# A change to a kernel

A Trainium2 kernel in raw Bass. Each change is traced through the code before it is run; then its result is given, and at the end why.

## The inputs

From the reference program:

~~~python
kernel_name = 'mk_gnn_preln_d4_gnn_r8_e872c0'
~~~

The reference program's inputs, by name, type and shape:

~~~text
x: float32 [12500, 64]
src: int32 [400000]
dst: int32 [400000]
edge_attr_32: float32 [400000, 32]
L0_gnn_W1: float32 [128, 64]
L0_gnn_b1: float32 [64]
L0_gnn_W2: float32 [64, 64]
L0_gnn_b2: float32 [64]
L1_gnn_W1_l: float32 [64, 128]
L1_gnn_b1: float32 [128]
L1_gnn_W1_r: float32 [64, 128]
L1_gnn_W2_l: float32 [128, 64]
L1_gnn_b2: float32 [64]
L1_gnn_W2_r: float32 [128, 64]
L2_gnn_W1: float32 [96, 128]
L2_gnn_b1: float32 [128]
L2_gnn_W2: float32 [128, 64]
L2_gnn_b2: float32 [64]
L2_gnn_W3: float32 [128, 128]
L2_gnn_b3: float32 [128]
L2_gnn_W4: float32 [128, 64]
L2_gnn_b4: float32 [64]
~~~

## The kernel

This version passes the check below. Parts that the changes do not touch are left out, as marked.

~~~python
import numpy as np
import concourse.bass as bass
from concourse import mybir
from contextlib import ExitStack
F32 = mybir.dt.float32
BF16 = mybir.dt.bfloat16
I32 = mybir.dt.int32
I16 = mybir.dt.int16
U8 = mybir.dt.uint8
F16 = mybir.dt.float16
ALU = mybir.AluOpType
ACT = mybir.ActivationFunctionType
AX = mybir.AxisListType.X
PART = 128
NODES, D = 12500, 64
EDGES, DE = 400000, 32
HID = 128
TILES = EDGES // PART
# ... lines 19 to 21 left out
SLOT = 4
SLOTS = 4
UNROLL = SLOT * SLOTS
ITERS = -(-(TILES + BLOCKS - 1) // UNROLL)
STEPS = ITERS * UNROLL
# ... lines 27 to 29 left out
MAP_CHUNKS = MAPPED // PART
STEP_COLS = MAPPED + UNROLL
# ... lines 32 to 48 left out
GROUPS = (ITERS * SLOTS + SLOTS) * SLOT_G
# ... lines 50 to 66 left out
ADJ_BLOCKS = ITERS * SLOTS * SLOT_G * GROUP // PART
# ... lines 68 to 71 left out
def gnn_kernel(nc, A, out):
    ctx = ExitStack()
    with ctx:
# ... lines 75 to 80 left out
        def S(name):
            if name not in sems:
                sems[name] = ctx.enter_context(nc.semaphore(name))
            return sems[name]
# ... lines 85 to 88 left out
        scan_table = dram("scan_table", (ITERS * SLOTS // 2, PART, 2 * SLOT * D))
# ... lines 90 to 92 left out
        r_table = dram("r_table", (NODES_PAD, HID))
# ... lines 94 to 105 left out
        tile_row = sb("tile_row", [1, STEP_COLS], I16)
# ... lines 107 to 118 left out
        rows = sb("rows", [PART, SLOTS, SLOT, HID])
# ... lines 120 to 123 left out
        w1_cat = sb("w1_cat", [2 * D, HID])
        w2_cat = sb("w2_cat", [HID, 2 * D])
        b1_col = sb("b1_col", [HID, 1])
        b2_row = sb("b2_row", [PART, D])
        w_r = sb("w_r", [D + 1, HID])
        w_e = sb("w_e", [SLOT * DE, HID])
        w_agg = sb("w_agg", [HID, D])
        b_agg = sb("b_agg", [D + 1, D])
        w3_h = sb("w3_h", [D + 1, HID])
        w_fold = sb("w_fold", [HID, HID])
        w3_a = sb("w3_a", [D, HID])
        b3_col = sb("b3_col", [HID, 1])
        w4 = sb("w4", [HID, D])
# ... lines 137 to 144 left out
        rows0 = rows[:, :, :, :].rearrange("p s k f -> p (s k f)").rearrange("p (n k f) -> p n k f", n=DEPTH, f=D)
        ps = ctx.enter_context(nc.psum_tensor("ps", [PART, 8, 512], F32))
# ... lines 147 to 150 left out
        def code_bufs(a):
# ... lines 152 to 154 left out
            return dict(hot=codes[:, 0:GROUP_CHUNKS * PART], low=codes[:, GROUP_CHUNKS * PART:2 * GROUP_CHUNKS * PART],
# ... lines 156 to 161 left out
        def adj_bufs(a):
            return dict(oh_hot=a("oh_hot", [PART, 2, SLOT_G, HOT], BF16), oh_low=a("oh_low", [PART, 2, SLOT_G, PART], BF16))
        def prep_bufs(a):
# ... lines 165 to 167 left out
            halves = big[:, 0:MAP_CHUNKS * PART].bitcast(I16).rearrange("p (k c e) -> p k c e", k=2, e=PART)
            return dict(ends=big[:, 0:2 * TILES].bitcast(I32).rearrange("p (k t) -> p k t", k=2), st_idx=a("st_idx", [PART, 2, MAP_CHUNKS], I16),
# ... lines 170 to 178 left out
                        foldT=a("foldT", [D, PART + D + 1]), rel16=halves[:, 0, :, :], mask16=halves[:, 1, :, :].bitcast(BF16),
# ... lines 180 to 182 left out
        def l0_bufs(a):
            part = PARTS_G * (PART + BLOCKS)
            return dict(hc=a("hc0", [PART, 2, CH, D]), qst=a("qst", [PART, 2, CH, D]), pres=a("pres", [PART, CH, D]),
                        hT=big[0:D + 1, part:part + 2 * CH_N].rearrange("p (b f) -> p b f", b=2))
        def ring_bufs(a):
            return dict(adj=a("ring", [PART, 4, HALF_B, PART], BF16))
        def l0_loop_bufs(a):
            pairs = lambda n, bufs: big[:, n * PAIRS_E:(n + bufs) * PAIRS_E].rearrange("p (b e) -> p b e", b=bufs)
            rel = a("rel_row", [PART, 2, 2, SLOT_E], I16)
            over = rel[:, :, :, :].rearrange("p b n e -> p (b n e)")[:, 0:2 * CH * D].bitcast(F32)
            return dict(rel=rel, mask=a("mask_row", [PART, DEPTH, PAIRS_E], BF16), over=over.rearrange("p (g f) -> p g f", f=D),
                        ohT=a("ohT", [PART, 2, SLOT_E], BF16), carry=a("carry", [PART, D]),
                        joined=pairs(0, 2), pre=pairs(2, 2), scan=pairs(4, 2), scanT=pairs(6, SLOTS))
        def sum_bufs(a):
            return dict(oh=a("oh_sum", [PART, SLOTS, SLOT, PART]))
        def l1_bufs(a):
            return dict(cat=a("cat1", [PART, CH, 2 * D]), catT=a("catT", [PART, CH_N]), h1T=a("h1T", [PART, CH_N]),
                        zst=a("zst", [PART, CH, D]), spare=a("zspare", [PART, CH, D]))
        rows_w = rows[:, :, :, :].rearrange("p s k f -> p (s k f)")
        PAIR = dict(cat=rows_w[:, 0:2 * PART].rearrange("p (b f) -> p b f", b=2), catT=rows_w[:, 2 * PART:4 * PART],
                    h1T=rows_w[:, 4 * PART:6 * PART], sums=rows_w[:, 6 * PART:6 * PART + 2 * (D + 1)].rearrange("p (b f) -> p b f", b=2),
                    inv=rows_w[:, 7 * PART + 16:7 * PART + 18],
                    spare=rows_w[:, 8 * PART:8 * PART + CH * D].rearrange("p (g f) -> p g f", f=D), z=squares)
        TURN = dict(hc=rows_w[:, 0:PART].rearrange("p (b f) -> p b f", b=2), hT=rows_w[0:D + 1, PART:3 * PART],
                    rst=rows_w[:, 3 * PART:5 * PART].rearrange("p (b f) -> p b f", b=2),
                    sums=rows_w[:, 5 * PART:6 * PART].rearrange("p (b f) -> p b f", b=2),
                    cen=rows_w[:, 6 * PART:7 * PART].rearrange("p (b f) -> p b f", b=2),
                    squares=rows_w[:, 12 * PART:13 * PART].rearrange("p (b f) -> p b f", b=2),
                    norm=rows_w[:, 13 * PART:13 * PART + 8].rearrange("p (k b) -> p k b", b=2))
        def l2_pre_bufs(a):
# ... lines 213 to 219 stand in the diff
                        spare=a("pieces_spare", [PART, CH, D]), norm=a("norm", [PART, 2, 4, CH]))
        with ExitStack() as l0_stack:
            kept = lambda name, shape, dt=F32: sb(name, shape, dt, l0_stack)
            GRP = code_bufs(kept)
            MP, L0 = stage(lambda a: (prep_bufs(a), l0_bufs(a)))
            ADJ = adj_bufs(kept)
            L0E = stage(l0_loop_bufs)
        SUM, L1, L2R, RING = (stage(m) for m in (sum_bufs, l1_bufs, l2_pre_bufs, ring_bufs))
        L2E, L2P = stage(lambda a: (l2_loop_bufs(a), l2_post_bufs(a)))
        L3 = dict(sums=rows[:, 0, 0, :].rearrange("p (b f) -> p b f", b=2))
        def bad_groups(eng):
            eng.wait_ge(S("bad_known"), 1)
            _, (bad,) = nc.values_load_multi_w_load_instructions(bad_row[0:1, 0:1], engines=[eng.engine], min_val=0,
                                                                 max_val=GROUPS)
            return bad
        block = ctx.enter_context(nc.Block())
        NORMS = ("l0", "l1a", "l2", "l3")
        DENSE = {"l1a": 0, "l1b": 1, "l3": 2}
        def finish(sp):
            sp.wait_ge(S("result"), 1)
            sp.dma_start(out[0:(BLOCKS - 1) * PART, :].rearrange(blocked, p=PART), x_sb[:, 0:BLOCKS - 1, :]
# ... lines 241 to 244 left out
        def _(sp):
            sp.dma_start(MP["ends"][:, :, :], A["tile_ends"].unsqueeze(0).to_broadcast([PART, 2, TILES])).then_inc(S("ends_spread"), 16)
            sp.dma_start(MP["first"][:, :], A["grains"]).then_inc(S("grains_loaded"), 16)
            sp.dma_start(x_sb[:, 0:BLOCKS - 1, :],
                         A["x"][0:(BLOCKS - 1) * PART, :].rearrange(blocked, p=PART)).then_inc(S("x_loaded"), 16)
            sp.wait_ge(S("x_zeroed"), 1)
            sp.dma_start(x_sb[0:LAST_ROWS, BLOCKS - 1, :], A["x"][(BLOCKS - 1) * PART:, :]).then_inc(S("x_loaded"), 16)
            for name, dst_ap in (("L1_gnn_W1_l", w1_cat[0:D, :]),
                                 ("L1_gnn_W1_r", w1_cat[D:2 * D, :]), ("L1_gnn_W2_l", w2_cat[:, 0:D]),
                                 ("L1_gnn_W2_r", w2_cat[:, D:2 * D]), ("L2_gnn_W2", w_agg[:, :]), ("L2_gnn_W4", w4[:, :])):
                sp.dma_start(dst_ap, A[name]).then_inc(S("weights"), 16)
            row = lambda name: A[name].rearrange("(o f) -> o f", o=1)
            column = lambda name: A[name].rearrange("(f o) -> f o", o=1)
            W1 = A["L0_gnn_W1"]
# ... lines 259 to 263 left out
            sp.dma_start(w_r[0:D, :], A["L2_gnn_W1"][0:D, :]).then_inc(S("weights"), 16)
            sp.dma_start(w_r[D:D + 1, :], row("L2_gnn_b1")).then_inc(S("weights"), 16)
            for k in range(SLOT):
                sp.dma_start(w_e[k * DE:(k + 1) * DE, :], A["L2_gnn_W1"][D:D + DE, :]).then_inc(S("weights"), 16)
            sp.dma_start(w3_h[0:D, :], A["L2_gnn_W3"][0:D, :]).then_inc(S("weights"), 16)
            sp.dma_start(w3_a[:, :], A["L2_gnn_W3"][D:2 * D, :]).then_inc(S("weights"), 16)
# ... lines 270 to 274 left out
            for h in range(2):
                sp.dma_start(w_msg[h * D:(h + 1) * D, h * D:(h + 1) * D], A["L0_gnn_W2"]).then_inc(S("weights"), 16)
            sp.wait_ge(S("steps_mapped"), 1)
            sp.dma_start(step_rows[0:1, :], tile_row[:, 0:MAPPED]).then_inc(S("steps_stored"), 16)
# ... lines 279 to 282 left out
            with sp.Fori(0, CHUNKS // 2) as i:
# ... lines 284 to 296 left out
            def node_rows(n, b):
                if not isinstance(n, int) or n >= SLOTS:
# ... lines 299 to 302 left out
            def mask_rows(g, q):
                if not isinstance(g, int) or g >= 2:
                    sp.wait_ge(S("l0_scan"), g * SLOTS - SLOTS)
                streams = step_mask[bass.ds(g * UNROLL, UNROLL), :].rearrange("(n h j) e -> h n j e", n=SLOTS, h=2)
# ... lines 307 to 327 left out
            def slot_ahead(b, s, stores=True):
                n = b * DEPTH + (AHEAD + s)
                place = AHEAD + s
                if s % 2 == 0 and (not isinstance(n, int) or n < ITERS * SLOTS + 2):
                    node_rows(n, place // 2 % 2)
                g = b * 2 + (1 + s // SLOTS)
                if s % SLOTS == 0 and (not isinstance(g, int) or g < ITERS):
# ... lines 335 to 338 left out
                if s % 2 and (not isinstance(m, int) or 0 <= m < ITERS * SLOTS):
# ... lines 340 to 342 left out
            with sp.Fori(1, ADJ_BLOCKS - 1) as b:
                for s in range(DEPTH):
                    slot_ahead(b, s)
            for s in range(ITERS * SLOTS + SCAN_LAG - (ADJ_BLOCKS - 1) * DEPTH - AHEAD):
                slot_ahead(ADJ_BLOCKS - 1, s)
            for b in range(2):
                sp.wait_ge(S(f"scan_stored{b}"), 16 * ITERS)
# ... lines 350 to 355 left out
            sp.dma_start(x_sb[:, 0:BLOCKS - 1, :],
                         A["x"][0:(BLOCKS - 1) * PART, :].rearrange(blocked, p=PART)).then_inc(S("x_loaded"), 16)
            sp.wait_ge(S("x_zeroed"), 2)
            sp.dma_start(x_sb[0:LAST_ROWS, BLOCKS - 1, :], A["x"][(BLOCKS - 1) * PART:, :]).then_inc(S("x_loaded"), 16)
            def adjacency_blocks(layer):
# ... lines 361 to 365 left out
                                 adjacency[k % 2][bass.ds(b + k // 2, 1), :, :].rearrange("o p f -> (o p) f")
                                 ).then_inc(S(f"adj_half{k}"), 16)
                for k in range(4):
                    half(0, k, layer != "l1b")
                with sp.Fori(1, HALF_B) as i:
                    for k in range(4):
                        half(i * 2, k, False)
            bad = bad_groups(sp)
            sp.wait_ge(S("sum_nodes"), 1)
            with sp.If(bad == 0):
                adjacency_blocks("l1a")
                adjacency_blocks("l1b")
            with sp.Else():
                sp.dma_start(h1_table.rearrange(blocked, p=PART), h_sb[:, :, :]).then_inc(S("sum_table"), 16)
                with sp.Fori(0, CHUNKS) as c:
                    sp.wait_ge(S("z_staged"), c + 1)
                    sp.dma_start(z_table[bass.ds(c * CH_N, CH_N), :].rearrange(blocked, p=PART), L1["zst"][:, :, :]
                                 ).then_inc(S("z_stored"), 16)
                sp.wait_ge(S("z_stored"), 16 * CHUNKS)
                with sp.Fori(0, CHUNKS) as c:
                    sp.wait_ge(S("r_staged"), c + 1)
                    sp.dma_start(r_table[bass.ds(c * CH_N, CH_N), :].rearrange(blocked, p=PART), L2R["rst"][:, :, :]
# ... lines 388 to 393 stand in the diff
            with sp.Else():
                sp.dma_start(h3_table.rearrange(blocked, p=PART), h_sb[:, :, :]).then_inc(S("sum_table"), 16)
                finish(sp)
        @block.gpsimd
        def _(pool):
            nc.gpsimd.memset(x_sb[:, BLOCKS - 1, :], 0.0).then_inc(S("x_zeroed"), 1)
            nc.gpsimd.iota(iota_f[:, :], [[1, PART]], base=0, channel_multiplier=0,
                           allow_small_or_imprecise_dtypes=True).then_inc(S("iotas"), 1)
            nc.gpsimd.iota(iota_p[:, :], [[0, 1]], base=0, channel_multiplier=1,
                           allow_small_or_imprecise_dtypes=True).then_inc(S("iotas"), 1)
            nc.gpsimd.iota(iota_hot[:, :], [[CODE, BLOCKS], [1, GROUP]], base=0, channel_multiplier=0,
                           allow_small_or_imprecise_dtypes=True).then_inc(S("iotas"), 1)
            pool.wait_ge(S("map_idx"), 1)
            for c in range(MAP_CHUNKS):
                nc.gpsimd.indirect_dma_start(out=GRP["got"][:, c, :], out_offset=None, in_=A["tile_table"],
                                             in_offset=bass.IndirectOffsetOnAxis(MP["cur"][:, c:c + 1], 0)).then_inc(S("map_got"), 16)
            def gathers0():
                with pool.Fori(0, ADJ_BLOCKS) as b:
                    for s in range(DEPTH):
                        pool.wait_ge(S("l0_idx"), b * DEPTH + (s + 1))
                        pool.sem_inc(S("pool_begun"), 1)
                        if s == 0:
                            nc.gpsimd.indirect_dma_start(out=GRP["near_got"][:, :], out_offset=None, in_=A["dst"].rearrange("(t e) -> t e", e=GRAINS),
# ... lines 417 to 422 left out
            def gathers(layer, table, width, turn=0):
                ready = turn * (ITERS + 1) * SLOTS
                with pool.Fori(0, ITERS) as i:
                    for s in range(SLOTS):
                        pool.wait_ge(S(f"{layer}_idx"), i * SLOTS + (ready + s + 1))
                        pool.sem_inc(S("pool_begun"), 1)
                        for k in range(SLOT):
                            nc.gpsimd.indirect_dma_start(
                                out=rows[:, s, k, 0:width], out_offset=None, in_=table,
# ... lines 432 to 434 left out
            for t in range(GROUP_BATCHES):
                if t >= BATCH:
                    pool.wait_ge(S("group_rows"), t - BATCH + 1)
                for c in range(t * BATCH, min((t + 1) * BATCH, REAL_CHUNKS)):
                    nc.gpsimd.indirect_dma_start(out=MP["win"][:, c, :, :].rearrange("p k e -> p (k e)"), out_offset=None, in_=A["windows"],
# ... lines 440 to 444 left out
            for b in range(2):
                pool.wait_ge(S(f"scan_stored{b}"), 16 * ITERS)
# ... lines 447 to 462 left out
            pool.wait_ge(S("r_ready"), 2)
            gathers("l2", r_table, HID)
# ... lines 465 to 468 left out
        def _(act):
            def indices(layer, i, s):
                nc.scalar.copy(idx[:, s, :], src_st[:, bass.ds(i * UNROLL + s * SLOT, SLOT)]).then_inc(S(f"{layer}_idx"), 1)
# ... lines 472 to 477 left out
            def q_chunk(c, b):
# ... lines 479 to 481 left out
                if not isinstance(c, int):
# ... lines 483 to 487 left out
            with act.Fori(1, CHUNKS // 2) as i:
# ... lines 489 to 491 left out
            for part in (slice(0, MAP_FIRST), slice(MAP_FIRST, MAP_CHUNKS)):
                sources = GRP["got"][:, part, 0:PART]
                nc.scalar.copy(sources.bitcast(F32), sources).then_inc(S("map_src"), 1)
            for t in range(MAP_BATCHES):
                act.wait_ge(S("map_turned"), t + 1)
                width = min(BATCH, MAP_CHUNKS - t * BATCH) * PART
                cols = slice(t * BATCH * PART, t * BATCH * PART + width)
                nc.scalar.copy(src_st[:, cols], ps[:, 2 * (t % 2), 0:width])
                nc.scalar.copy(rel_st[:, cols], ps[:, 2 * (t % 2) + 1, 0:width]).then_inc(S("map_done"), 1)
            for t in range(GROUP_BATCHES):
                act.wait_ge(S("group_turned"), t + 1)
                width = min(BATCH, REAL_CHUNKS - t * BATCH) * PART
                cols = slice(t * BATCH * PART, t * BATCH * PART + width)
# ... lines 505 to 512 left out
            def relu0(m, s):
                act.wait_ge(S("l0_preT"), m + 1)
                if not isinstance(m, int) or m >= 2:
                    act.wait_ge(S("l0_msg"), m - 1)
                nc.scalar.activation(L0E["pre"][:, s % 2, :], ps[:, 1, 0:PAIRS_E], ACT.Relu).then_inc(S("l0_relu"), 1)
            def turned0(m, s, done):
                act.wait_ge(S("l0_turn"), m + 1)
                if not isinstance(m, int) or m >= SLOTS:
                    act.wait_ge(S(f"scan_stored{s // 2 % 2}"), done * 16)
                nc.scalar.copy(L0E["scanT"][:, s % SLOTS, :], ps[:, 1, PAIRS_E:]).then_inc(S("l0_turned"), 1)
            def slot0(b, s):
# ... lines 524 to 529 left out
                if not isinstance(n, int) or n >= 2:
                    turned0(n - 2, (s - 2) % SLOTS, b * 2 + (s - 2) // SLOTS)
            def indices0(b, s):
                if s == 0:
                    if not isinstance(b, int) or b:
# ... lines 535 to 543 left out
            with act.Fori(2, ADJ_BLOCKS) as b:
# ... lines 545 to 547 left out
            for m in range(ITERS * SLOTS - 2, ITERS * SLOTS):
                turned0(m, m % SLOTS, m // SLOTS)
            def sums(layer):
                used = DENSE[layer] * ITERS * SLOTS
                for s in range(SLOTS):
                    indices("sum", 0, s)
                with act.Fori(0, ITERS) as i:
# ... lines 555 to 557 left out
            def source_pair(m):
# ... lines 559 to 564 left out
                if not isinstance(m, int):
                    act.wait_ge(S("r_stored"), m * 16)
                nc.scalar.copy(TURN["rst"], ps[:, 3, 0:2 * HID].rearrange("p (b f) -> p b f", b=2)).then_inc(S("r_staged"), 1)
# ... lines 568 to 572 left out
            with act.If(bad == 0):
                with act.Fori(0, HALF_B) as m:
# ... lines 575 to 579 left out
                with act.Fori(1, HALF_B) as m:
                    source_pair(m)
                act.wait_ge(S("r_stored"), 16 * HALF_B)
                act.sem_inc(S("r_ready"), 1)
            with act.Else():
                sums("l1a")
                with act.Fori(0, CHUNKS) as c:
                    act.wait_ge(S("l1_cat"), c + 1)
                    nc.scalar.copy(L1["catT"][:, :], ps[:, 0:2, :].rearrange("p b f -> p (b f)")[:, 0:CH_N]).then_inc(S("l1_catT"), 1)
                    act.wait_ge(S("l1_hid"), c + 1)
                    for b in range(2):
                        ins = nc.scalar.activation(L1["h1T"][:, b * CH_N // 2:(b + 1) * CH_N // 2], ps[:, 2 + b, 0:CH_N // 2],
                                                   ACT.Relu, bias=b1_col[:, :])
                    ins.then_inc(S("l1_h1T"), 1)
                    act.wait_ge(S("l1_zy"), c + 1)
                    nc.scalar.copy(L1["zst"][:, :, :], ps[:, 4:6, :].rearrange("p b (g f) -> p (b g) f", f=2 * D)[:, 0:CH, 0:D]
                                   ).then_inc(S("z_staged"), 1)
                    act.wait_ge(S("z_stored"), c * 16 + 16)
                sums("l1b")
                standard_deviation("l2")
                with act.Fori(0, CHUNKS) as c:
                    act.wait_ge(S("l2_hT"), c + 1)
                    nc.scalar.copy(L2R["hT"][0:D, :], ps[0:D, 0:2, :].rearrange("p b f -> p (b f)")[:, 0:CH_N]).then_inc(S("l2_hT_out"), 1)
                    act.wait_ge(S("l2_r"), c + 1)
                    nc.scalar.copy(L2R["rst"][:, :, :], ps[:, 2:4, :].rearrange("p b (g f) -> p (b g) f", f=HID)[:, 0:CH, :]
                                   ).then_inc(S("r_staged"), 1)
                    act.wait_ge(S("r_stored"), c * 16 + 16)
            def attributes(i, s):
                _, tiles = nc.values_load_multi_w_load_instructions(
                    tile_row[:, bass.ds(i * UNROLL + s * SLOT, SLOT)], engines=[act.engine], min_val=0, max_val=TILES - 1,
                    skip_runtime_bounds_check_because="tile_row is clamped to TILES - 1 when it is made")
                for k in range(SLOT):
                    nc.scalar.dma_start(L2E["ea"][k * DE:(k + 1) * DE, s, :], A["edge_attr_T"][bass.ds(tiles[k], 1), :, :]
# ... lines 613 to 633 stand in the diff
                act.wait_ge(S("l3_variance"), n + 1)
                nc.scalar.activation(L2P["norm"][:, n % 2, 2, :], L2P["norm"][:, n % 2, 1, :], ACT.Sqrt, bias=eps_t[:, :],
                                     scale=1.0 / D).then_inc(S("l3_deviation"), 1)
            for n in range(CHUNKS):
                act.wait_ge(S("l2_mT"), n + 1)
                nc.scalar.copy(L2P["mT"][:, :], ps[:, 0:2, :].rearrange("p b f -> p (b f)")[:, 0:CH_N])
                nc.scalar.copy(L2P["hT"][:, :], ps[0:D + 1, 2:4, :].rearrange("p b f -> p (b f)")[:, 0:CH_N]).then_inc(S("l2_mT_out"), 1)
                act.wait_ge(S("l2_g"), n + 1)
                nc.scalar.activation(L2P["gT"][:, :].rearrange("p (b f) -> p b f", b=2), ps[:, 4:6, 0:CH_N // 2], ACT.Relu,
                                     bias=b3_col[:, :]).then_inc(S("l2_gT"), 1)
                if n >= 2:
                    deviation3(n - 2)
            for n in range(CHUNKS - 2, CHUNKS):
                deviation3(n)
            with act.If(bad == 0):
                with act.Fori(0, HALF_B - 1) as i:
                    act.wait_ge(S("l3_x"), i + 1)
                    nc.scalar.dma_start(out[bass.ds(i * (2 * PART), 2 * PART), :].rearrange(blocked, p=PART),
                                        x_sb[:, bass.ds(i * 2, 2), :]).then_inc(S("out_stored"), 16)
                act.wait_ge(S("l3_x"), HALF_B)
                nc.scalar.dma_start(out[(BLOCKS - 2) * PART:(BLOCKS - 1) * PART, :], x_sb[:, BLOCKS - 2, :]).then_inc(S("out_stored"), 16)
                nc.scalar.dma_start(out[(BLOCKS - 1) * PART:, :], x_sb[0:LAST_ROWS, BLOCKS - 1, :]).then_inc(S("out_stored"), 16)
# ... lines 656 to 659 left out
        def _(dve):
# ... lines 661 to 699 left out
            link(vec.tensor_scalar(junk[:, 0:TILES], MP["ends"][:, 0, :], MP["cols"][:, 1:2], 0.0, ALU.is_lt, ALU.add,
                                   accum_out=MP["cols"][:, 2:3]))
            link(vec.tensor_scalar(junk[:, TILES:2 * TILES], MP["ends"][:, 1, :], MP["cols"][:, 0:1], 0.0, ALU.is_lt, ALU.add,
# ... lines 703 to 715 left out
            for m in range(MAP_MMS):
                cols = slice(m * MAP_COLS, (m + 1) * MAP_COLS)
                dve.wait_ge(S("steps_summed"), m + 1)
                link(vec.tensor_tensor(junk[0:1, 0:MAP_COLS], ps[0:1, 2 * (m % 2), 0:MAP_COLS], iota_v[0:1, cols], ALU.add))
                vec.tensor_scalar(tile_row[:, cols], junk[0:1, 0:MAP_COLS], float(TILES - 1), None, ALU.min)
# ... lines 721 to 751 left out
            def blocks_of(i, s):
                _, got = nc.values_load_multi_w_load_instructions(
                    block_row[:, bass.ds(i * UNROLL + s * SLOT, SLOT)], engines=[dve.engine], min_val=0, max_val=BLOCKS,
                    skip_runtime_bounds_check_because="block_row is clamped to BLOCKS when it is made")
                return got
            def one_hot(out_ap, source, i, s):
                for k in range(SLOT):
                    ins = vec.tensor_scalar(out_ap[:, k, :], iota_f[:, :], source[:, bass.ds(i * UNROLL + s * SLOT + k, 1)],
                                            None, ALU.is_equal)
                return ins
            def add_up(layer, width, i, s, bank, m):
                got = blocks_of(i, s)
                for k in range(SLOT):
                    target = acc(width)[:, bass.ds(got[k], 1), :].rearrange("p o f -> p (o f)")
                    vec.tensor_tensor(target, target, bank[:, k * width:(k + 1) * width], ALU.add).then_inc(S(f"{layer}_added"), 1)
                    dve.wait_ge(S(f"{layer}_added"), m * SLOT + k + 1)
# ... lines 768 to 776 left out
            def q_ahead(c, b):
                if not isinstance(c, int) or c >= 2:
# ... lines 779 to 801 left out
            with dve.Fori(1, CHUNKS // 2) as i:
# ... lines 803 to 809 left out
            link(vec.tensor_tensor_scan(MP["before"][:, 1:], MP["ones"][:, 0:BLOCKS], ps[:, 6, 0:BLOCKS], 0.0, ALU.mult, ALU.add))
# ... lines 811 to 818 left out
            for part in (slice(0, MAP_FIRST), slice(MAP_FIRST, MAP_CHUNKS)):
# ... lines 820 to 828 left out
            for t in range(GROUP_BATCHES):
                count = min(BATCH, REAL_CHUNKS - t * BATCH)
                chunks = slice(t * BATCH, t * BATCH + count)
# ... lines 832 to 846 left out
                if t == 2:
                    dve.wait_ge(S("folded"), 2)
                    vec.tensor_copy(w_fold[:, :], ps[:, 0, 0:HID])
                    link(vec.tensor_tensor(w3_h[:, :], w3_h[:, :], ps[0:D + 1, 0, HID:2 * HID], ALU.add))
# ... lines 851 to 859 left out
            def ohT0(n, s, i):
                dve.wait_ge(S(f"l0_rel{s // 2}"), i * 16 + 16)
                if not isinstance(n, int) or n >= 2:
                    dve.wait_ge(S("l0_pre"), n - 1)
                vec.tensor_scalar(L0E["ohT"][:, s % 2, :], L0E["rel"][:, s // 2, s % 2, :], iota_p[:, :], None, ALU.is_equal).then_inc(S("l0_ohT"), 1)
            def join0(n, s, b):
                dve.wait_ge(S(f"l0_rows{s}"), b * (16 * SLOT) + 16 * SLOT)
                dve.wait_ge(S("l0_pre"), n + 1)
                if not isinstance(n, int) or n >= 2:
                    dve.wait_ge(S("l0_preT"), n - 1)
                vec.tensor_tensor(L0E["joined"][:, s % 2, :].rearrange("p (j h f) -> p h j f", j=SLOT // 2, h=2),
                                  ps[:, 0, 0:SLOT * D].rearrange("p (h j f) -> p h j f", h=2, f=D),
                                  rows0[:, s, :, :].rearrange("p (h j) f -> p h j f", h=2), ALU.add).then_inc(S("l0_joined"), 1)
            def scan0(m, s, b):
                dve.wait_ge(S("l0_msg"), m + 1)
                dve.wait_ge(S(f"l0_mask{s // SLOTS}"), b * 32 + 32)
                if not isinstance(m, int) or m >= 2:
                    dve.wait_ge(S("l0_turn"), m - 1)
                if not isinstance(m, int) or m >= 1:
# ... lines 879 to 886 left out
            def low0(b, s):
                n1 = b * DEPTH + s + 1
                if not isinstance(n1, int) or n1 >= 2:
# ... lines 890 to 893 left out
            def slot0(b, s):
# ... lines 895 to 898 left out
                if not isinstance(m, int) or m >= 0:
# ... lines 900 to 909 left out
            with dve.Fori(1, ADJ_BLOCKS - 1) as b:
# ... lines 911 to 947 left out
            with dve.Fori(ADJ_BLOCKS - 1, ADJ_BLOCKS) as b:
                for s in range(DEPTH):
                    slot0(b, s)
            scan0(ITERS * SLOTS - 1, DEPTH - 1, ADJ_BLOCKS - 1)
# ... lines 952 to 973 left out
            with dve.Fori(0, CHUNKS // 2) as i:
                for b in range(2):
                    add_maxima(i * 2 + b, b, i)
            def sums(layer, width):
                done = DENSE[layer] * ITERS * SLOTS
                clear("sum", width, DENSE[layer])
                for s in range(SLOTS):
                    one_hot(SUM["oh"][:, s, :, :], rel_st, 0, s).then_inc(S("sum_oh"), 1)
                with dve.Fori(0, ITERS) as i:
                    for s in range(SLOTS):
                        dve.wait_ge(S("sum_sum"), i * SLOTS + (done + s + 1))
                        add_up("sum", width, i, s, ps[:, s, :], i * SLOTS + (done + s))
                        one_hot(SUM["oh"][:, s, :, :], rel_st, i + 1, s).then_inc(S("sum_oh"), 1)
# ... lines 987 to 996 left out
            def block_sums(layer, width):
                with dve.Fori(0, HALF_B) as i:
# ... lines 999 to 1010 left out
            pieces_of(D + 1, slice(0, BLOCKS), h_sb[:, :, :], squares, 0)
            link(vec.memset(rows[:, :, :, D:D + 1], 1.0))
            dve.sem_inc(S("sum_nodes"), 1)
            def node_pair(i):
                pair = bass.ds(i * 2, 2)
                if not isinstance(i, int):
# ... lines 1017 to 1069 left out
            with dve.If(bad == 0):
                node_pair(0)
                with dve.Fori(1, HALF_B) as i:
# ... lines 1073 to 1076 left out
                with dve.Fori(0, CHUNKS) as c:
# ... lines 1078 to 1081 left out
                with dve.Fori(1, HALF_B) as i:
                    update_pair(i)
                dve.sem_inc(S("r_ready"), 1)
            with dve.Else():
# ... lines 1086 to 1092 left out
                with dve.Fori(0, CHUNKS) as c:
# ... lines 1094 to 1111 left out
                        lambda: vec.tensor_reduce(small[:, 0, :], x_sb[:, :, :], AX, ALU.add),
                        lambda: vec.tensor_scalar(small[:, 0, :], small[:, 0, :], 1.0 / D, None, ALU.mult),
                        lambda: vec.tensor_tensor(h_sb[:, :, :], x_sb[:, :, :], mean, ALU.subtract),
                        lambda: vec.tensor_tensor(squares, h_sb[:, :, :], h_sb[:, :, :], ALU.mult))):
                    step().then_inc(S("l2_pair"), 1)
                    dve.wait_ge(S("l2_pair"), k + 1)
                vec.tensor_reduce(small[:, 1, :], squares, AX, ALU.add).then_inc(S("variance"), 1)
                dve.wait_ge(S("deviation"), NORMS.index("l2") + 1)
                dve.sem_inc(S("dve_begun"), 1)
                vec.reciprocal(small[:, 3, :], small[:, 2, :]).then_inc(S("l2_pair"), 1)
                dve.wait_ge(S("l2_pair"), 8)
                normed(h_sb[:, :, :], 0, BLOCKS).then_inc(S("l2_pair"), 1)
                vec.memset(L2R["hT"][D:D + 1, :], 1.0)
                dve.wait_ge(S("l2_pair"), 9)
                with dve.Fori(0, CHUNKS) as c:
                    vec.tensor_copy(L2R["hc"][:, :, :], h_sb[:, bass.ds(c * CH, CH), :]).then_inc(S("l2_h"), 1)
                    dve.wait_ge(S("l2_hT"), c + 1)
                dve.sem_inc(S("r_ready"), 1)
            clear("l2", HID)
            dve.wait_ge(S("r_ready"), 2)
            for s in range(SLOTS):
                one_hot(L2E["oh"][:, s, :, :], rel_st, 0, s).then_inc(S("l2_oh"), 1)
# ... lines 1134 to 1156 stand in the diff
                if n >= 2:
                    dve.wait_ge(S("l2_mT"), n - 1)
                vec.tensor_tensor(L2P["m"][:, n % 2, :, :], acc(HID)[:, g, :], broadcast(deg_inv[:, g], [PART, CH, HID]), ALU.mult)
                vec.tensor_copy(L2P["hi"][:, n % 2, :, 0:D], h_sb[:, g, :])
                vec.tensor_copy(L2P["hi"][:, n % 2, :, D:D + 1], has_edge[:, g].unsqueeze(2)).then_inc(S("l2_nodes"), 1)
            def update2(n):
                g = order[n]
                x, h, norm = x_sb[:, g, :], h_sb[:, g, :], [L2P["norm"][:, n % 2, k, :] for k in range(4)]
                dve.wait_ge(S("l2_out"), n + 1)
                y = ps[:, 6 + n % 2, 0:CH * D].rearrange("p (g f) -> p g f", f=D)
                link(vec.tensor_tensor(x, x, y, ALU.add))
                dve.sem_inc(S("l2_x"), 1)
                link(vec.tensor_tensor(x, x, b4_row[:, :].unsqueeze(1).to_broadcast([PART, CH, D]), ALU.add))
                link(vec.tensor_reduce(norm[0], x, AX, ALU.add))
                link(vec.tensor_scalar(norm[0], norm[0], 1.0 / D, None, ALU.mult))
                link(vec.tensor_tensor(h, x, broadcast(norm[0], [PART, CH, D]), ALU.subtract))
                link(vec.tensor_tensor(L2P["squares"][:, :, :], h, h, ALU.mult))
                link(vec.tensor_reduce(norm[1], L2P["squares"][:, :, :], AX, ALU.add))
                dve.sem_inc(S("l3_variance"), 1)
            def sources3(n):
                g = order[n]
# ... lines 1178 to 1195 left out
            with dve.If(bad == 0):
                with dve.Fori(0, HALF_B) as i:
# ... lines 1198 to 1211 left out
        def _(pe):
            mm = nc.tensor.matmul
# ... lines 1214 to 1216 left out
            mm(ps[:, 0, 0:1], MP["tri"][:, 0, :], MP["cols"][:, 4:5], start=True, stop=True).then_inc(S("block_summed"), 1)
            pe.wait_ge(S("block_cols"), 2)
            mm(ps[:, 0, 1:2], MP["tri"][:, 1, :], MP["cols"][:, 6:7], start=True, stop=True).then_inc(S("block_summed"), 1)
            pe.wait_ge(S("block_cols"), 3)
            mm(ps[:, 4, 0:BLOCKS], MP["ones"][:, :], MP["diag"][:, 0:BLOCKS], start=True, stop=True).then_inc(S("block_summed"), 1)
            for m in range(MAP_MMS):
                cols = slice(m * MAP_COLS, (m + 1) * MAP_COLS)
                if m >= 2:
                    pe.wait_ge(S("steps_read"), m - 1)
                mm(ps[0:1, 2 * (m % 2), 0:MAP_COLS], MP["cols"][:, 7:8], begun[:, cols], start=True, stop=True)
                mm(ps[0:1, 2 * (m % 2) + 1, 0:MAP_COLS], ones_col, begun[:, cols], start=True, stop=True).then_inc(S("steps_summed"), 1)
            pe.wait_ge(S("steps_read"), MAP_MMS)
            turned = lambda rows_, b0, k: ps[0:rows_, b0 + k // 4, (k % 4) * PART:(k % 4 + 1) * PART]
            def q_chunk(c, b, first=False, last=False):
# ... lines 1231 to 1238 left out
                for n in range(PARTS_G):
                    ins = mm(ps[:, 6, 0:BLOCKS], MP["low_hot"][0:CLERKS, b, n, :], MP["high_hot"][0:CLERKS, b, n, :],
# ... lines 1241 to 1243 left out
                if not isinstance(c, int) or c >= 2:
                    pe.wait_ge(S("l0_piece"), c * 4 - 4)
                    pe.wait_ge(S("q_staged"), c - 1)
                for k in range(CH):
                    ins = mm(turned(PART, 2 + 2 * b, k), L0["hT"][:, b, k * PART:(k + 1) * PART], w_pq[:, :], start=True, stop=True)
# ... lines 1249 to 1251 left out
            with pe.Fori(1, CHUNKS // 2 - 1) as i:
# ... lines 1253 to 1257 left out
            mm(ps[:, 7, 0:BLOCKS], MP["upto"][:, :], MP["hist"][:, :], start=True, stop=False)
            mm(ps[:, 7, 0:BLOCKS], MP["ones"][:, :], MP["before"][:, 0:BLOCKS], start=False, stop=True).then_inc(S("nodes_counted"), 1)
            pe.wait_ge(S("grains_counted"), 2)
            for k, begin in enumerate((1, 2, 0)):
                ins = mm(ps[:, 7, PART:PART + REAL_CHUNKS], MP["odd"][:, k, :],
# ... lines 1263 to 1273 left out
            for t in range(GROUP_BATCHES):
# ... lines 1275 to 1287 left out
                if t == 1:
                    pe.wait_ge(S("fold_turned"), 1)
                    mm(ps[:, 0, 0:HID], MP["foldT"][:, 0:PART], w3_a[:, :], start=True, stop=True)
                    mm(ps[0:D + 1, 0, HID:2 * HID], MP["foldT"][:, PART:], w3_a[:, :], start=True, stop=True).then_inc(S("folded"), 1)
            pe.wait_ge(S("group_done"), GROUP_BATCHES)
            def blocks0(i, s):
                _, got = nc.values_load_multi_w_load_instructions(
                    block_row[:, bass.ds(i * UNROLL + s * SLOT, SLOT)], engines=[pe.engine], min_val=0, max_val=BLOCKS,
                    skip_runtime_bounds_check_because="block_row is clamped to BLOCKS when it is made")
                return got
            def expand0(n, s, got):
                pe.wait_ge(S("l0_ohT"), n + 1)
                if not isinstance(n, int) or n >= 1:
                    pe.wait_ge(S("l0_joined"), n)
                for k in range(SLOT):
                    for piece in range(3):
                        ins = mm(ps[:, 0, k * D:(k + 1) * D], L0E["ohT"][:, s % 2, k * PART:(k + 1) * PART],
# ... lines 1305 to 1307 left out
            def pairs0(m, s, i):
                pe.wait_ge(S("l0_joined"), m + 1)
                if not isinstance(m, int) or m >= 1:
                    pe.wait_ge(S("l0_relu"), m)
                if not isinstance(m, int) or m >= 3:
                    pe.wait_ge(S("l0_turned"), m - 2)
                pe.sem_inc(S("pe_begun"), 1)
                for j in range(SLOT // 2):
                    ins = nc.tensor.transpose(ps[:, 1, j * PART:(j + 1) * PART],
                                              L0E["joined"][:, s % 2, j * PART:(j + 1) * PART], ident[:, :])
                ins.then_inc(S("l0_preT"), 1)
            def msg0(m, s, i):
                pe.wait_ge(S("l0_relu"), m + 1)
                if not isinstance(m, int) or m >= 1:
                    pe.wait_ge(S("l0_scan"), m)
                mm(ps[:, 2, 0:PAIRS_E], w_msg[:, :], L0E["pre"][:, s % 2, :], start=True, stop=True).then_inc(S("l0_msg"), 1)
            def turn0(m, s, related):
                pe.wait_ge(S("l0_scan"), m + 1)
                pe.wait_ge(S("l0_relu"), related)
                if not isinstance(m, int) or m >= 1:
# ... lines 1328 to 1333 left out
            def build0(i, s, pair):
                n = i * SLOTS + s
                pe.wait_ge(S("l0_hot"), n + 1)
                if not isinstance(n, int) or n >= 1:
                    pe.wait_ge(S("l0_evac"), n * 2 - 1 + pair)
                for g in range(pair * HALF_G, (pair + 1) * HALF_G):
                    at = (g % 2) * GROUP_COLS
                    ins = mm(ps[:, 4 + g // 2, at:at + HOT], ADJ["oh_low"][:, s % 2, g, :], ADJ["oh_hot"][:, s % 2, g, :],
                             start=True, stop=True)
                ins.then_inc(S("l0_built"), 1)
            def slot0(i, s):
                n = i * SLOTS + s
                if not isinstance(n, int) or n >= 1:
# ... lines 1347 to 1352 left out
                if not isinstance(n, int) or n >= 2:
# ... lines 1354 to 1357 left out
            with pe.Fori(1, ITERS) as i:
                for s in range(SLOTS):
                    slot0(i, s)
            last = ITERS * SLOTS - 1
            msg0(last, last % SLOTS, ITERS)
            for m in (last - 1, last):
                turn0(m, m % 2, last + 1)
            mm(ps[0:1, 0, 511:512], GRP["sum"][:, :], ones_col, start=True, stop=True).then_inc(S("bad_total"), 1)
            def sums(layer, width):
                turn = DENSE[layer]
                with pe.Fori(0, ITERS) as i:
                    for s in range(SLOTS):
                        pe.wait_ge(S(f"sum_rows{s}"), i * (16 * SLOT) + 16 * SLOT * (turn * ITERS + 1))
                        pe.wait_ge(S("sum_oh"), i * SLOTS + (turn * (ITERS + 1) * SLOTS + s + 1))
                        for k in range(SLOT):
                            ins = mm(ps[:, s, k * width:(k + 1) * width], SUM["oh"][:, s, k, :], rows[:, s, k, 0:width],
                                     start=True, stop=True)
                        ins.then_inc(S("sum_sum"), 1)
            def hidden_turn(m):
                pe.wait_ge(S("l1_nodes"), m + 1)
                if not isinstance(m, int) or m:
# ... lines 1379 to 1382 left out
            def hidden(m):
                pe.wait_ge(S("l1_catT"), m + 1)
                mm(ps[:, 3, 0:2 * PART], w1_cat[:, :], PAIR["catT"], start=True, stop=True).then_inc(S("l1_hid"), 1)
            def hidden_out(m):
                pe.wait_ge(S("l1_h1T"), m + 1)
                if not isinstance(m, int) or m:
                    pe.wait_ge(S("l1_y"), m)
                for k in range(2):
                    ins = mm(turned(PART, 4, k), PAIR["h1T"][:, k * PART:(k + 1) * PART], w2_cat[:, :], start=True, stop=True)
# ... lines 1392 to 1398 left out
            def source_out(m):
                pe.wait_ge(S("l2_hT_out"), m + 1)
                for k in range(2):
                    ins = mm(turned(PART, 3, k), TURN["hT"][:, k * PART:(k + 1) * PART], w_r[:, :], start=True, stop=True)
                ins.then_inc(S("l2_r"), 1)
            def block_sums(layer, width, between=()):
                t = split(width, BLOCKS)
                def half(i, k, first):
# ... lines 1407 to 1409 left out
                    for h in range(HALF_B):
# ... lines 1411 to 1413 left out
                        ins = mm(ps[:, k // 2, 0:3 * width], RING["adj"][:, k, h, :],
# ... lines 1415 to 1419 left out
                with pe.Fori(1, HALF_B) as i:
# ... lines 1421 to 1424 left out
                for work in between:
                    work(HALF_B - 1)
# ... lines 1427 to 1432 left out
            with pe.Else():
                sums("l1a", D + 1)
                pe.wait_ge(S("sum_added"), STEPS)
                with pe.Fori(0, CHUNKS) as c:
# ... lines 1437 to 1441 left out
                    for b in range(2):
                        ins = mm(ps[:, 2 + b, 0:CH_N // 2], w1_cat[:, :], L1["catT"][:, b * CH_N // 2:(b + 1) * CH_N // 2],
                                 start=True, stop=True)
                    ins.then_inc(S("l1_hid"), 1)
                    pe.wait_ge(S("l1_h1T"), c + 1)
                    for k in range(CH):
                        ins = mm(turned(PART, 4, k), L1["h1T"][:, k * PART:(k + 1) * PART], w2_cat[:, :], start=True, stop=True)
                    ins.then_inc(S("l1_zy"), 1)
                pe.wait_ge(S("z_staged"), CHUNKS)
                pe.wait_ge(S("sum_nodes"), 2)
                sums("l1b", D)
                pe.wait_ge(S("sum_added"), 2 * STEPS)
                with pe.Fori(0, CHUNKS) as c:
                    pe.wait_ge(S("l2_h"), c + 1)
                    pe.sem_inc(S("pe_begun"), 1)
                    for k in range(CH):
                        ins = nc.tensor.transpose(turned(D, 0, k), L2R["hc"][:, k, :], ident[:, :])
                    ins.then_inc(S("l2_hT"), 1)
                    pe.wait_ge(S("l2_hT_out"), c + 1)
                    for k in range(CH):
                        ins = mm(turned(PART, 2, k), L2R["hT"][:, k * PART:(k + 1) * PART], w_r[:, :], start=True, stop=True)
                    ins.then_inc(S("l2_r"), 1)
# ... lines 1464 to 1497 stand in the diff
                pe.wait_ge(S("l2_nodes"), n + 1)
                if n >= 1:
                    pe.wait_ge(S("l2_mT_out"), n)
                for k in range(CH):
                    nc.tensor.transpose(turned(PART, 0, k), L2P["m"][:, n % 2, k, :], ident[:, :])
                for k in range(CH):
                    ins = nc.tensor.transpose(turned(D + 1, 2, k), L2P["hi"][:, n % 2, k, :], ident[:, :])
                ins.then_inc(S("l2_mT"), 1)
            def update2(n):
                pe.wait_ge(S("l2_gT"), n + 1)
                if n >= 2:
                    pe.wait_ge(S("l2_x"), n - 1)
                for k in range(CH):
                    ins = mm(ps[:, 6 + n % 2, k * D:(k + 1) * D], L2P["gT"][:, k * PART:(k + 1) * PART], w4[:, :], start=True, stop=True)
                ins.then_inc(S("l2_out"), 1)
            def hidden2(n):
                pe.wait_ge(S("l2_mT_out"), n + 1)
                if n >= 1:
                    pe.wait_ge(S("l2_gT"), n)
                for b in range(2):
                    mm(ps[:, 4 + b, 0:CH_N // 2], w_fold[:, :], L2P["mT"][:, halves[b]], start=True, stop=False)
                    ins = mm(ps[:, 4 + b, 0:CH_N // 2], w3_h[:, :], L2P["hT"][:, halves[b]], start=False, stop=True)
# ... lines 1520 to 1534 left out
def kernel(**inputs):
# ... lines 1536 to 1539 left out
    arrays["edge_attr_T"] = np.ascontiguousarray(
        np.asarray(inputs["edge_attr_32"]).reshape(TILES, PART, DE).transpose(0, 2, 1))
    src, dst = (np.asarray(inputs[name]) for name in ("src", "dst"))
    tiles = np.concatenate([np.full(1, -1, dst.dtype), dst])
    arrays["tile_ends"] = np.ascontiguousarray(dst.reshape(TILES, PART)[:, [0, PART - 1]].T)
    arrays["tile_table"] = np.concatenate([src.reshape(TILES, PART), tiles[:-1].reshape(TILES, PART)[:, 0:1], dst.reshape(TILES, PART)], axis=1)
# ... lines 1546 to 1557 left out
~~~

## The check

Each version is built for the chip and then run in the instruction-level simulator with its race detector on. The run must end, and the outputs must be finite and agree with the reference within bounds. A version can fail by a data race, a semaphore race, a deadlock, NaN or inf, wrong values, a read of memory that it has not written, or a refusal by the build. The simulator fills memory that was never written with NaN and refuses most reads of bytes that still belong to an earlier tile.

## Change 1, to the kernel above

~~~diff
--- before.py
+++ after.py
@@ -213,7 +213,7 @@
             return dict(hc=a("hc2", [PART, CH, D]), hT=a("hT2", [D + 1, CH_N]), rst=a("rst", [PART, CH, HID]))
         def l2_loop_bufs(a):
             return dict(oh=a("oh2", [PART, SLOTS, SLOT, PART]), ea=a("ea", [SLOT * DE, SLOTS, PART]),
-                        act=a("act2", [PART, 2, SLOT, HID]))
+                        act=a("act2", [PART, SLOTS, SLOT, HID]))
         def l2_post_bufs(a):
             return dict(m=a("m2", [PART, 2, CH, HID]), hi=a("hi", [PART, 2, CH, D + 1]), mT=a("mT", [PART, CH_N]),
                         hT=a("hTi", [D + 1, CH_N]), gT=a("gT", [PART, CH_N]), squares=a("squares", [PART, CH, D]),
@@ -388,6 +388,21 @@
                                  ).then_inc(S("r_stored"), 16)
                 sp.wait_ge(S("r_stored"), 16 * CHUNKS)
                 sp.sem_inc(S("r_ready"), 1)
+            def attributes(i, s):
+                _, tiles = nc.values_load_multi_w_load_instructions(
+                    tile_row[:, bass.ds(i * UNROLL + s * SLOT, SLOT)], engines=[sp.engine], min_val=0, max_val=TILES - 1,
+                    skip_runtime_bounds_check_because="tile_row is clamped to TILES - 1 when it is made")
+                if not isinstance(i, int):
+                    sp.wait_ge(S("l2_pre"), i * SLOTS + (s + 1 - SLOTS))
+                for k in range(SLOT):
+                    sp.dma_start(L2E["ea"][k * DE:(k + 1) * DE, s, :], A["edge_attr_T"][bass.ds(tiles[k], 1), :, :]
+                                 .rearrange("o f e -> (o f) e")).then_inc(S(f"l2_ea{s}"), 16)
+            sp.wait_ge(S("r_ready"), 2)
+            for s in (0, 2):
+                attributes(0, s)
+            with sp.Fori(1, ITERS) as i:
+                for s in (0, 2):
+                    attributes(i, s)
             sp.wait_ge(S("sum_nodes"), 3)
             with sp.If(bad == 0):
                 adjacency_blocks("l3")
@@ -613,21 +628,23 @@
                                         .rearrange("o f e -> (o f) e")).then_inc(S(f"l2_ea{s}"), 16)
             def relu2(n, s, i):
                 act.wait_ge(S("l2_joined"), n + 1)
-                joined = L2E["act"][:, s % 2, :, :].rearrange("p k f -> p (k f)")
+                joined = L2E["act"][:, s, :, :].rearrange("p k f -> p (k f)")
                 nc.scalar.activation(joined, joined, ACT.Relu).then_inc(S("l2_relu"), 1)
                 indices("l2", i + 1, s)
             for s in range(SLOTS):
                 indices("l2", 0, s)
             act.wait_ge(S("r_ready"), 2)
-            for s in range(SLOTS):
+            for s in (1, 3):
                 attributes(0, s)
             for s in range(SLOTS):
                 relu2(s, s, 0)
-                attributes(1, s)
+                if s % 2:
+                    attributes(1, s)
             with act.Fori(1, ITERS - 1) as i:
                 for s in range(SLOTS):
                     relu2(i * SLOTS + s, s, i)
-                    attributes(i + 1, s)
+                    if s % 2:
+                        attributes(i + 1, s)
             for s in range(SLOTS):
                 relu2((ITERS - 1) * SLOTS + s, s, ITERS - 1)
             def deviation3(n):
@@ -1134,23 +1151,21 @@
             def join2(n, s, i):
                 dve.wait_ge(S(f"l2_rows{s}"), i * (16 * SLOT) + 16 * SLOT)
                 dve.wait_ge(S("l2_pre"), n + 1)
-                if not isinstance(n, int) or n >= 2:
-                    dve.wait_ge(S("l2_sum"), n - 1)
-                vec.tensor_tensor(L2E["act"][:, s % 2, :, :], ps[:, 0:SLOT, 0:HID], rows[:, s, :, :], ALU.add
+                vec.tensor_tensor(L2E["act"][:, s, :, :], ps[:, 0:SLOT, s % 2 * HID:(s % 2 + 1) * HID], rows[:, s, :, :], ALU.add
                                   ).then_inc(S("l2_joined"), 1)
             def gather2(m, s, i):
                 dve.wait_ge(S("l2_sum"), m + 1)
-                add_up("l2", HID, i, s, ps[:, 4 + s % 2, :], m)
+                add_up("l2", HID, i, s, ps[:, 4 + s, :], m)
                 one_hot(L2E["oh"][:, s, :, :], rel_st, i + 1, s).then_inc(S("l2_oh"), 1)
-            join2(0, 0, 0)
-            for s in range(1, SLOTS):
+            for s in range(SLOTS):
                 join2(s, s, 0)
-                gather2(s - 1, s - 1, 0)
+            gather2(0, 0, 0)
             with dve.Fori(1, ITERS) as i:
                 for s in range(SLOTS):
                     join2(i * SLOTS + s, s, i)
-                    gather2(i * SLOTS + (s - 1), (s - 1) % SLOTS, i + (s - 1) // SLOTS)
-            gather2(ITERS * SLOTS - 1, SLOTS - 1, ITERS - 1)
+                    gather2(i * SLOTS + (s - 3), (s - 3) % SLOTS, i + (s - 3) // SLOTS)
+            for s in range(1, SLOTS):
+                gather2((ITERS - 1) * SLOTS + s, s, ITERS - 1)
             order = [slice(c * CH, (c + 1) * CH) for c in reversed(range(CHUNKS))]
             def means2(n):
                 g = order[n]
@@ -1464,34 +1479,31 @@
                 pe.wait_ge(S("r_staged"), CHUNKS)
             def pre2(n, s, i):
                 pe.wait_ge(S(f"l2_ea{s}"), i * (16 * SLOT) + 16 * SLOT)
-                if not isinstance(n, int) or n >= 1:
-                    pe.wait_ge(S("l2_joined"), n)
+                if not isinstance(n, int) or n >= 2:
+                    pe.wait_ge(S("l2_joined"), n - 1)
                 for k in range(SLOT):
                     strip = slice(k * DE, (k + 1) * DE)
-                    ins = mm(ps[:, k, 0:HID], L2E["ea"][strip, s, :], w_e[strip, :], start=True, stop=True)
+                    ins = mm(ps[:, k, s % 2 * HID:(s % 2 + 1) * HID], L2E["ea"][strip, s, :], w_e[strip, :], start=True, stop=True)
                 ins.then_inc(S("l2_pre"), 1)
             def sum2(m, s, i):
                 pe.wait_ge(S("l2_relu"), m + 1)
                 pe.wait_ge(S("l2_oh"), m + 1)
-                if not isinstance(m, int) or m >= 2:
-                    pe.wait_ge(S("l2_added"), (m - 1) * SLOT)
+                if not isinstance(m, int) or m >= SLOTS:
+                    pe.wait_ge(S("l2_added"), (m - (SLOTS - 1)) * SLOT)
                 for k in range(SLOT):
-                    ins = mm(ps[:, 4 + s % 2, k * HID:(k + 1) * HID], L2E["oh"][:, s, k, :], L2E["act"][:, s % 2, k, :],
+                    ins = mm(ps[:, 4 + s, k * HID:(k + 1) * HID], L2E["oh"][:, s, k, :], L2E["act"][:, s, k, :],
                              start=True, stop=True)
                 ins.then_inc(S("l2_sum"), 1)
-            def slot2(i, s):
-                for lag, work in ((0, pre2), (1, sum2)):
-                    sl, it = (s - lag) % SLOTS, i + (-1 if s < lag else 0)
-                    m = i * SLOTS + (s - lag)
-                    if isinstance(m, int) and not 0 <= m < ITERS * SLOTS:
-                        continue
-                    work(m, sl, it)
-            for s in range(SLOTS):
-                slot2(0, s)
-            with pe.Fori(1, ITERS) as i:
+            for n in range(2 * SLOTS):
+                pre2(n, n % SLOTS, n // SLOTS)
+                if n >= 2:
+                    sum2(n - 2, (n - 2) % SLOTS, (n - 2) // SLOTS)
+            with pe.Fori(2, ITERS) as i:
                 for s in range(SLOTS):
-                    slot2(i, s)
-            slot2(ITERS, 0)
+                    pre2(i * SLOTS + s, s, i)
+                    sum2(i * SLOTS + (s - 2), (s - 2) % SLOTS, i + (s - 2) // SLOTS)
+            for s in (2, 3):
+                sum2((ITERS - 1) * SLOTS + s, s, ITERS - 1)
             pe.wait_ge(S("l2_added"), STEPS)
             halves = [slice(b * CH_N // 2, (b + 1) * CH_N // 2) for b in range(2)]
             def turn2(n):
~~~

### Trace

1. The hunks in order.
 - `act2` grows from 2 to `SLOTS` pieces.
 - SP gains `attributes`, loading `ea` for slots 0 and 2, incrementing `l2_ea{s}` and waiting on `r_ready` and `l2_pre`.
 - Activation keeps slots 1 and 3 and its `relu2` uses `act[:, s]`.
 - On Vector, `join2` reads half `s % 2` of banks 0 to 3 and drops its `l2_sum` wait. `gather2` reads bank `4 + s` and lags three slots.
 - On the PE, `pre2` writes the half `s % 2` and waits `l2_joined >= n - 1`. `sum2` writes bank `4 + s`, waits four slots back and lags two. The prologue and epilogue are rewritten.

2. Space. With `SLOT = 4`, `HID = 128` and F32, one `act` piece is 2048 bytes, so growth is 4096 bytes per partition. The stage holds `oh2` at 8192, `ea` at 2048 and `act2` at 8192, which is 18432 bytes before `l2_post_bufs`. `CH` and the stage helper are left out, so the total cannot be formed. The RING stage, `[PART, 4, HALF_B, PART]` in BF16, takes 1024 bytes per `HALF_B`. From 12500 nodes, 98 blocks give `HALF_B` 49, or 50176 bytes. If `CH` were 7, the post buffers would be 7168 + 3640 + 3 × 3584 + 1792 + 1792 + 224 = 25368, and the stage 43800. No space fault is shown.

3. Are the SP loads safe? SP reads `tile_row` after its earlier `sp.wait_ge(S("steps_mapped"), 1)`. `sp.wait_ge(S("r_ready"), 2)` is the same gate Activation uses before writing `ea`. In the good branch Activation and Vector each add one; in the other branch SP and Vector do. For slot 0, i = 1, SP waits `l2_pre >= 4 + 1 - 4 = 1`, so pre 0 has finished reading `ea[:, 0]`. For slot 2, i = 1, it waits 3, so pre 2 is done. The last trip has the same distance. Each `l2_ea{s}` has one issuing engine: even s on SP, odd s on Activation. Two loads in flight on one semaphore would need the next trip's load issued before pre read this one, and the `l2_pre` wait excludes that. Activation issues slot 1 of trip 1 after `relu2(1)`, which follows join 1 and hence pre 1. These close.

4. Vector's order and the `act` reuse. The prologue is join 0, 1, 2, 3, then gather 0. Trip 1 is join 4, gather 1, join 5, gather 2, join 6, gather 3, join 7, gather 4. For s = 0, `(0 - 3) % 4` = 1 and `(0 - 3) // 4` = -1, so gather 1 uses slot 1 of trip 0. Join 4 overwrites `act[:, 0]`, last read by sum 0. Gather 0 before it waits `l2_sum >= 1`, which covers the dropped wait. In general join n follows gather n - 4. The last trip ends with gather (ITERS-1)*4, and `for s in range(1, SLOTS)` takes the remaining three.

5. The sum banks. Sum 4 writes bank 4, read by gather 0; it waits `l2_added >= (4 - 3) * 4 = 4`, and gather 0 makes four increments. Sum 5 waits 8, and gather 1 reads bank 5. Each bank has one outstanding product, so no bank conflict arises there. `update2` later writes banks 6 and 7 after `pe.wait_ge(S("l2_added"), STEPS)`. Operands are F32, at most 512 columns in one bank per group, and each `start=True` product stands alone.

6. Is there a cycle? The PE prologue is pre 0, pre 1, pre 2, sum 0, pre 3, sum 1, ... pre 7, sum 5. Pre 2 needs join 0, which needs pre 0 and rows. Sum 0 needs relu 0 and the first one-hot. Join 4 needs pre 4, which needs join 2 and the load issued by SP after pre 0. Sum 4 needs one-hot 5, made in gather 0, and gather 0 needs sum 0. Gather 1 needs sum 1, issued right after pre 3, which needs join 1. In a middle trip, n = 40: pre 40, sum 38; sum 38 needs relu 38 and gather 34, and gather 34 needs sum 34, far behind. The epilogue issues sums for slots 2 and 3 of the last trip. No cycle, and all counts reach their ends.

7. The halves of banks 0 to 3. The writer is `mm(ps[:, k, s % 2 * HID:(s % 2 + 1) * HID], ...)` with k = 0..3. The reader is `ps[:, 0:SLOT, s % 2 * HID:(s % 2 + 1) * HID]`. One bank holds 512 fp32 columns, so columns 0:128 and 128:256 of bank k lie in the same bank, on the same 128 partitions. Bytes never overlap between neighbours: pre 2 reuses columns 0:128 after `l2_joined >= 1`, meaning join 0 is done. Byte-wise the double buffer holds.

8. Can a PE write and a Vector read meet in one bank? Join 0 may begin once `l2_pre >= 1` and `l2_rows0` is full. Pre 1 waits only for `l2_ea1`, since `n >= 2` is false. Nothing makes pre 1 wait for join 0, or join 0 wait for pre 1. Then pre 2 waits `l2_joined >= 1`, so join 1 may be reading columns 128:256 of banks 0 to 3 while pre 2 writes columns 0:128 of them.

9. Do other waits order them? For middle n = 40 the PE queue reads pre 39, sum 37, pre 40. Sum 37 waits relu 37, implying join 37. Pre 40 adds `l2_joined >= 39`, implying join 38. Join 39 waits `l2_pre >= 40`, satisfied by pre 39. The load for pre 40 on SP waits `l2_pre >= 37`, which says nothing of join 39. For odd n, Activation's load follows relu n - 4. Vector's gather 35 and its waits on sum 35 do not reach pre 40 either. Join 39 and pre 40 remain unordered on every trip.

10. What this means on the chip: the Trainium skill's PSUM page states that a TensorE write and a VectorE access to one bank × quadrant at once raise `PSUM_COLLISION`, disjoint columns included, and that guarding must go by bank rather than address. The replaced `pe.wait_ge(S("l2_joined"), n)` made pre n wait for join n - 1 and kept the bank exclusive. Changing it to n - 1 removes that protection. Column separation does not close the question.

11. Remaining places. The strips of `pre2` still go to different banks k, so two row tiles never share a bank within a slot, and strip k returns always to bank k. The index copy for trip i + 1 follows the relu, hence the join, so `rows[:, s]` is free before the gather. These hold.

12. Weighing. Space, loads, `act` reuse, sum banks and progress hold on the printed lines. The fault is the unordered pair pre n and join n - 1 on banks 0 to 3, present from pre 1 on. Its actual overlap depends on timing, but the missing order is in every trip. The values would be right byte-wise, so the forecast is a bank conflict reported as a data race.

Verdict before the run: it fails with a data race (chance of passing: 14 in 100).

### Result

The version failed with a data race.

~~~text
PsumBankConflict: PSUM bank conflict (core 0): DVE READ(ps) and the earlier PE WRITE(ps) both use PSUM bank 0, partitions 0-31, and nothing orders them: the earlier instruction is PE instruction #40451 and engine DVE is only synchronized with PE instructions through #40450.
Prior Instruction I-9842 :  PE Matmult wait:S[l2_ea1]>=64 out=[dt.float32@ps_set+128:[[4096, 128], [1, 128]]] in=[dt.float32@w_e_set:[[128, 32], [1, 128]], dt.float32@ea_set+128:[[512, 32], [1, 128]]] start_tensor_calc=True stop_tensor_calc=True tile_size=(32, 128) tile_position=(0, 0) 
Current Instruction I-5626 : DVE TensorTensor wait:S[l2_pre]>=1 out=[dt.float32@act2_set:[[2048, 128], [1, 512]]] in=[dt.float32@ps_set:[[4096, 128], [512, 4], [1, 128]], dt.float32@rows_set:[[2048, 128], [1, 512]]] op=AluOpType.add  update:S[l2_joined]++1
~~~

## Trying a fix

Step 8 found this fault. Prior PE Matmult #40451 is strip 0 of pre 1 (`l2_ea1`, `ps+128`); current DVE TensorTensor is join 0 (`l2_pre` >= 1, `ps` columns 0:128). Both use bank 0. Pre n needs its former wait on join n - 1.

~~~diff
--- before.py
+++ after.py
@@ -1480,6 +1480,6 @@
             def pre2(n, s, i):
                 pe.wait_ge(S(f"l2_ea{s}"), i * (16 * SLOT) + 16 * SLOT)
-                if not isinstance(n, int) or n >= 2:
-                    pe.wait_ge(S("l2_joined"), n - 1)
+                if not isinstance(n, int) or n >= 1:
+                    pe.wait_ge(S("l2_joined"), n)
                 for k in range(SLOT):
                     strip = slice(k * DE, (k + 1) * DE)
~~~

Join n - 1 waits for pre n - 1, and pre n now waits for join n - 1, so PE and Vector alternate on banks 0 to 3. The stricter wait risks a cycle, but join n - 1 needs at most gather n - 5, whose sum is issued after pre n - 3, so none forms. The split loads, four `act2` pieces, four sum banks and both lags remain. Left-out lines before banks 6 and 7 are first used are the remaining risk. Chance of passing: 87 in 100.

The patched version passed the check.

The run confirms that restoring the wait clears the conflict with the rest of the change kept; it was not run on a chip. The patch cures the fault, since both parities share banks 0 to 3. It gives up the overlap of pre n with join n - 1, so the two column halves buy none. Regaining it needs another bank layout. The pass also answers the forecast's doubt about banks 6 and 7. No hunk was tested alone.

## Why change 1 failed

The deciding rule is from the Trainium skill's PSUM page: between two engines, PSUM is guarded by bank × quadrant, not by address, so separate columns need the same order as shared ones. Before the change, `pe.wait_ge(S("l2_joined"), n)` under `n >= 1` kept pre n behind join n - 1.

A run on a chip can go wrong when the accesses overlap: the page measures `PSUM_COLLISION` and wrong reads even at disjoint columns (this kernel was not run there).

The trace in hindsight. The forecast was right, by the right cause. Step 8 decided it, and step 10 gave the bank rule. Step 7's "Byte-wise the double buffer holds" stands.

One sentence is too broad. Step 3, on two loads sharing one `l2_ea{s}`: "the `l2_pre` wait excludes that". That wait is only in SP's `attributes`; for slots 1 and 3 the Activation load has none and is held by `act.wait_ge(S("l2_joined"), n + 1)` in `relu2`, which implies the pre, as step 3 says later for slot 1. The conclusion is unchanged.

Step 2's 43800 bytes recounts correctly but rests on a guessed `CH` of 7. The run got past the build, so the failing version's space is settled. No second fault was named, and the patched version's pass showed none.

To carry over. When a PSUM double buffer is made from halves of one bank and the wait between the PE write and the Vector read is relaxed by a slot, check bank × quadrant rather than columns. The same holds for any two of TensorE, VectorE and ScalarE, two reads included. When moving the halves to separate banks, check also that matmuls of different row tiles cannot write one bank × quadrant at the same time.
